# A change to a kernel

A Trainium2 kernel in raw Bass for eight cores. Each change is traced through the code before it is run; then its result is given, and at the end why.

## The inputs

From the reference program:

~~~python
kernel_name = 'mk_seq_preln_d1_jaxref_1024_35d2e1'
def setup_inputs(seed: int = 0):
    np.random.seed(seed)
    _w = jnp.asarray
    def _L0_attn_setup():
        import jax, jax.numpy as jnp
        import numpy as np
        EMBED = 1024
        N_HEAD = 16
        HEAD_DIM = EMBED // N_HEAD
        key = jax.random.key(seed)
        ks = jax.random.split(key, 9)
        def xavier(k, shape, fan_in, fan_out):
            bound = float(np.sqrt(6.0 / (fan_in + fan_out)))
            return jax.random.uniform(k, shape, jnp.float32, -bound, bound)
        x = jax.random.normal(ks[0], (4, 2048, EMBED), jnp.float32)
        wq = xavier(ks[1], (N_HEAD, EMBED, HEAD_DIM), EMBED, HEAD_DIM)
        wk = xavier(ks[2], (N_HEAD, EMBED, HEAD_DIM), EMBED, HEAD_DIM)
        wv = xavier(ks[3], (N_HEAD, EMBED, HEAD_DIM), EMBED, HEAD_DIM)
        bq = jnp.zeros((N_HEAD, 1, HEAD_DIM), jnp.float32)
        bk = jnp.zeros((N_HEAD, 1, HEAD_DIM), jnp.float32)
        bv = jnp.zeros((N_HEAD, 1, HEAD_DIM), jnp.float32)
        bnd = 1.0 / float(np.sqrt(EMBED))
        wo = jax.random.uniform(ks[4], (EMBED, EMBED), jnp.float32, -bnd, bnd)
        bo = jax.random.uniform(ks[5], (EMBED,), jnp.float32, -bnd, bnd)
        return {'x': x, 'wq': wq, 'bq': bq, 'wk': wk, 'bk': bk, 'wv': wv, 'bv': bv, 'wo': wo, 'bo': bo}
    _L0_attn_in = _L0_attn_setup()
    def _L0_ffn_setup():
        import jax, jax.numpy as jnp
        import numpy as np
        D_IN, D_HID = (1024, 4096)
        def _ternary(key, shape):
            return jax.random.randint(key, shape, -1, 2).astype(jnp.float32)
        def _tlin(x, w, s):
            return jnp.einsum('bsi,oi->bso', x, w) * s
        key = jax.random.key(seed)
        ks = jax.random.split(key, 12)
        inv = lambda fan: 1.0 / np.sqrt(fan).astype(np.float32)
        return {'x': jax.random.normal(ks[0], (4, 2048, D_IN), dtype=jnp.float32), 'w1_w': _ternary(ks[1], (D_HID, D_IN)), 'w1_s': jax.random.uniform(ks[2], (D_HID,), dtype=jnp.float32) * inv(D_IN), 'w2_w': _ternary(ks[3], (D_HID, D_IN)), 'w2_s': jax.random.uniform(ks[4], (D_HID,), dtype=jnp.float32) * inv(D_IN), 'h1_w': _ternary(ks[5], (D_HID, D_HID)), 'h1_s': jax.random.uniform(ks[6], (D_HID,), dtype=jnp.float32) * inv(D_HID), 'h2_w': _ternary(ks[7], (D_HID, D_HID)), 'h2_s': jax.random.uniform(ks[8], (D_HID,), dtype=jnp.float32) * inv(D_HID), 'w3_w': _ternary(ks[9], (D_IN, D_HID)), 'w3_s': jax.random.uniform(ks[10], (D_IN,), dtype=jnp.float32) * inv(D_HID)}
    _L0_ffn_in = _L0_ffn_setup()
    _d = {
        "L0_attn_x": _L0_attn_in["x"],
        "L0_attn_wq": _L0_attn_in["wq"],
        "L0_attn_bq": _L0_attn_in["bq"],
        "L0_attn_wk": _L0_attn_in["wk"],
        "L0_attn_bk": _L0_attn_in["bk"],
        "L0_attn_wv": _L0_attn_in["wv"],
        "L0_attn_bv": _L0_attn_in["bv"],
        "L0_attn_wo": _L0_attn_in["wo"],
        "L0_attn_bo": _L0_attn_in["bo"],
        "L0_ffn_w1_w": _L0_ffn_in["w1_w"],
        "L0_ffn_w1_s": _L0_ffn_in["w1_s"],
        "L0_ffn_w2_w": _L0_ffn_in["w2_w"],
        "L0_ffn_w2_s": _L0_ffn_in["w2_s"],
        "L0_ffn_h1_w": _L0_ffn_in["h1_w"],
        "L0_ffn_h1_s": _L0_ffn_in["h1_s"],
        "L0_ffn_h2_w": _L0_ffn_in["h2_w"],
        "L0_ffn_h2_s": _L0_ffn_in["h2_s"],
        "L0_ffn_w3_w": _L0_ffn_in["w3_w"],
        "L0_ffn_w3_s": _L0_ffn_in["w3_s"],
    }
    _x0 = _d["L0_attn_x"]
    _d["L0_attn_x"] = jax.random.normal(jax.random.fold_in(jax.random.key(seed), 1), (8, 2048, 1024), dtype=_x0.dtype)
    del _x0
    return _d
~~~

## The kernel

This version passes the check below. Parts that the changes do not touch are left out, as marked.

~~~python
import itertools
import numpy as np
from contextlib import ExitStack
import concourse.bass as bass
import concourse.mybir as mybir
from concourse.bass_utils import run_bass_kernel_spmd
F32 = mybir.dt.float32
BF16 = mybir.dt.bfloat16
AF = mybir.ActivationFunctionType
ALU = mybir.AluOpType
AX = mybir.AxisListType
B, S, D, H, E, HID = 8, 2048, 1024, 16, 64, 4096
KD = D // 128
# ... lines 14 to 32 left out
def side_items():
# ... lines 34 to 46 left out
    window(OSTART, OSTART + 56, *[("o", m) for m in range(KD)], ("l", 0), ("l", 1))
    return out
def rounds_of(item):
    return 1 if item[0] in ("nk", "nq") else KD
GROUPS = tuple((a, a + 2) for a in range(0, TC, 2))
LANDS = (7, 9, 11, 13, 16, 18.5, 21, 23, 25.5, 28, 33, 36, 38.5, 41, 43.5, 46, 37)
def input_order():
    jobs, users, left, came = {}, {}, {}, {}
    def job(name, eng, us, after, prio, lag):
        jobs[name] = (eng, us, prio, lag)
        left[name] = len(after)
        came[name] = 0.0
        for a in after:
            users.setdefault(a, []).append(name)
    for c in range(TC):
        g = [i for i, (a, b) in enumerate(GROUPS) if a <= c < b][0]
        job(("x", c), "in", 0.0, [], 0, 0.0)
        job(("bn", c), "DVE", 1.6, [("x", c)], (2, c), 0.1)
        job(("nz", c), "ACT", 1.19, [("nw", g)] + ([("tr", c - 4)] if c >= 4 else []), (1, c), 0.1)
        job(("tr", c), "PE", 0.55, [("nz", c)] + ([("kt", c - 2)] if c >= 2 else []), (0, c), 0.2)
        job(("kt", c), "ACT", 0.97, [("tr", c)], (1, c), 0.1)
        job(("v", c), "PE", 1.74, [("kt", c), ("wv", 0)] + ([("kv", c - 2)] if c >= 2 else []), (3, c), 0.2)
        job(("kv", c), "DVE", 0.7, [("v", c)], (3, c), 0.1)
    job(("wv", 0), "in", 0.0, [], 0, 0.0)
    for g, (a, b) in enumerate(GROUPS):
        job(("ve", g), "DVE", 0.2, [("bn", b - 1)], (1, g), 0.1)
        job(("rw", g), "ACT", 0.5, [("ve", g)], (0, g), 0.1)
        job(("nw", g), "DVE", 1.35, [("rw", g)], (0, g), 0.1)
    for x, (w, blk) in enumerate((("k", 0), ("q", 0), ("k", 1), ("q", 1), ("k", 2), ("k", 3))):
        after = [("kt", 4 * blk + 3)] + ([("kq", x - 1 if x == 5 else x - 2)] if x >= 2 else [])
        job(("qk", x), "PE", 1.74, after, (2 if x < 5 else 0, x), 0.2)
        job(("kq", x), "ACT", 0.7, [("qk", x)], (2 if x < 5 else 0, x), 0.1)
    for x, need in enumerate((("kq", 3), ("kq", 3), ("kq", 5))):
        job(("sq", x), "DVE", 0.75, [need] + ([("nm", 0)] if x == 2 else []), (2, 20 + x) if x < 2 else (0, 20), 0.1)
        job(("nm", x), "PE", 0.43, [("sq", x)] + ([("fm", x - 1)] if x else [("kq", 4)]), (1, x), 0.2)
        job(("fm", x), "DVE", 1.5, [("nm", x)], (2, 30 + x) if x < 2 else (0, 30), 0.1)
    soon = [(LANDS[n[1]] if n[0] == "x" else LANDS[TC] if n[0] == "wv" else 0.0, n) for n in jobs if not left[n]]
    ready = {"PE": [], "ACT": [], "DVE": []}
# ... lines 85 to 89 left out
    while ("fm", 2) not in begun:
        for t, n in sorted(y for y in soon if y[0] <= now + 1e-9):
            soon.remove((t, n))
            if jobs[n][0] == "in":
# ... lines 94 to 97 left out
                continue
            ready[jobs[n][0]].append(n)
        if any(t <= now + 1e-9 for t, n in soon):
            continue
# ... lines 102 to 120 left out
def pe_pick(ready, rank, val, now):
    best = None
    for n in ready:
        if n[0] == "S":
            return n
        if n[0] == "V":
            turn = n[2] != val["way"]
            if n[1] != val["next"][n[2]] or (turn and now < val["end"] + TURN - 1e-9):
                continue
# ... lines 130 to 136 left out
def timetable(side, norms, late_values):
# ... lines 138 to 140 left out
    def job(name, eng, us, after, prio, lag=None):
        after = [a for a in after if a is not None]
        eng_of[name], took[name], left[name], rank[name] = eng, us, len(after), prio
        late[name] = {"PE": 0.27, "ACT": 0.08, "DVE": 0.1, "SP": 2.3}[eng] if lag is None else lag
        users.setdefault(name, [])
        for a in after:
            users.setdefault(a, []).append(name)
    for c in late_values:
        job(("vs", c, 0), "PE", 1.75, [("vk", c - 2)] if c - 2 in late_values else [], (1, -50.0 + c))
        job(("vk", c), "DVE", 0.7, [("vs", c, 0)], (0, 0))
    for it in range(NS):
# ... lines 152 to 154 left out
        after = [("E", it - 2) if it >= 2 else None]
        if it % 32 == 0 and (j or h):
            after += [("F", at[("q", j, h)])] + ([("F", at[("k", j, 1)])] if j and not h else [])
        job(("S", it), "PE", 0.216, after, (0, 0))
        after = [("S", it)] + ([("V", it - NPB, 0), ("V", it - NPB, 1)] if it >= NPB else [])
        if it % 32 == 0:
            after += [("M", x) for x in (norms.index(("nq", j, h)), norms.index(("nk", j, 1))) if x >= 3]
        job(("E", it), "ACT", 1.1, after, (1, it))
        after = [("E", it)] + ([("C", I - 1)] if c == 0 and I else [])
        if I == 0 and c in late_values:
            after += [("vk", c)]
        if c == 0 and j == 4 and h == 0:
            after += [("F", at[("v", 7)])]
        for o in range(2):
            job(("V", it, o), "PE", 0.216, after, (1, it + VLAG))
        if c == TC - 1 and I < NB - 1:
            job(("C", I), "DVE", 1.4, [("V", it, 0), ("V", it, 1), ("D", I - 2) if I >= 2 else None], (0, 0))
            job(("DR", I), "SP", 1.1, [("C", I), ("RC", I - 1) if I else None], (0, it))
            job(("RC", I), "DVE", 0.25, [("DR", I)], (1, 0))
            job(("DB", I), "SP", 4.5, [("RC", I), ("D", I - 1) if I else None], (0, it), 4.0)
            job(("D", I), "DVE", 1.4, [("DB", I)], (2, 0))
    total, done = {}, {}
    for x, a, b in side:
        total[a] = total.get(a, 0) + 2 * rounds_of(x) + 6
    for x, (item, a, b) in enumerate(side):
        kind, nr = item[0], rounds_of(item)
        free = ("F", x - 1) if x else None
        want = done.get(a, 0)
        done[a] = want + 2 * nr + 6
        if kind == "l":
            job(("R", x, 0), "PE", 1.0, [free, ("ST", KD - 1)], (1, a))
            job(("F", x), "DVE", 2.2, [("R", x, 0)], (1, 0))
            job(("VA", item[1]), "DVE", 1.0, [("F", x)], (1, 0))
            continue
        for r in range(2 * nr):
            after = ([free] if x else [("vk", c) for c in late_values]) if r == 0 else [("R", x, r - 1)] if r == nr else []
            if kind in ("nk", "nq") and r == 0:
                after += [("Q", norms.index(item))]
            if kind == "o" and r == 0:
                after += [("D", 2 * (8 + NBOTH) - 1)]
            job(("R", x, r), "PE", 0.216, after, (1, a + (b - a) * (want + r + 3) / total[a]))
        last = [("R", x, 2 * nr - 1)]
        if kind in ("q", "k"):
            n = norms.index(("n" + kind,) + item[1:])
            job(("F", x), "DVE", 1.3, last, (1, 0))
            job(("Q", n), "DVE", 0.75, [("F", x)] + ([("R", at[norms[n - 2]], 1)] if n >= 5 else []), (2, 0))
        elif kind == "v":
            job(("F", x), "DVE", 1.4, last, (1, 0))
        elif kind in ("nq", "nk"):
            n = norms.index(item)
            job(("F", x), "DVE", 1.3, last, (1, 0))
# ... lines 206 to 220 stand in the diff
    gate = {n for n in eng_of if n[0] == "R" and n[2] > 0}
    held = set()
    came = {n: 0.0 for n in eng_of}
    soon = [(0.0, n) for n in eng_of if not left[n]]
    val = {"next": [0, 0], "way": 0, "end": -9.0}
    now, n_left, step = 0.0, len(eng_of), {"PE": -1, "ACT": 0}
    while n_left:
        for t, n in [y for y in soon if y[0] <= now + 1e-9]:
            soon.remove((t, n))
            if n in gate:
                held.add(n)
            else:
                ready[eng_of[n]].append(n)
        moved = False
        for e in engines:
            while ready[e] and busy[e] <= now + 1e-9:
                if e == "PE":
                    pick = pe_pick(ready[e], rank, val, now)
                    if pick is None:
                        break
                else:
                    pick = min(ready[e], key=lambda y: (rank[y][0], came[y] if rank[y][0] else 0, rank[y], str(y)))
                ready[e].remove(pick)
                if pick[0] == "S":
                    step["PE"] = pick[1]
                elif pick[0] == "E":
                    step["ACT"] = pick[1]
                else:
                    steps[e][step["PE" if e == "PE" else "ACT"]].append(pick)
                busy[e] = now + took[pick]
                if pick[0] == "V":
                    val["next"][pick[2]] = pick[1] + 1
                    val["way"], val["end"] = pick[2], busy[e]
                n_left -= 1
                moved = True
                for u in users[pick]:
                    left[u] -= 1
                    came[u] = max(came[u], now + took[pick] + late[pick])
                    if not left[u]:
                        soon.append((came[u], u))
                nxt = ("R", pick[1], pick[2] + 1) if pick[0] == "R" else None
                if nxt in gate:
                    gate.remove(nxt)
                    if nxt in held:
# ... lines 265 to 267 left out
        later += [busy[e] for e in engines if ready[e] and busy[e] > now + 1e-9]
        if ready["PE"] and busy["PE"] <= now + 1e-9:
# ... lines 270 to 275 left out
def build_nc():
    nc = bass.Bass("TRN2", target_bir_lowering=False)
    xst = nc.dram_tensor("xst", [128, KD * S], F32, kind="ExternalInput").ap()
# ... lines 279 to 287 left out
    w1_d = nc.dram_tensor("w1", [KH, 128, KD * 128], F32, kind="ExternalInput").ap()
    w2_d = nc.dram_tensor("w2", [KH, 128, KD * 128], F32, kind="ExternalInput").ap()
    h1_d = nc.dram_tensor("h1", [KH, 128, KH * 128], F32, kind="ExternalInput").ap()
    h2_d = nc.dram_tensor("h2", [KH, 128, KH * 128], F32, kind="ExternalInput").ap()
    w3_d = nc.dram_tensor("w3", [KD, 128, KH * 128], F32, kind="ExternalInput").ap()
# ... lines 293 to 296 left out
    s3_d = nc.dram_tensor("s3", [128, KD], F32, kind="ExternalInput").ap()
    out_fm = nc.dram_tensor("out_fm", [128, KD * S], F32, kind="ExternalOutput").ap()
    x2hbm = nc.dram_tensor("x2hbm", [128, KD * S], F32, kind="Internal").ap()
    xn1d = nc.dram_tensor("xn1d", [128, KD * THALF], BF16, kind="Internal").ap()
# ... lines 301 to 310 left out
    s3_sb = nc.alloc_sbuf_tensor("s3_sb", [128, KD], F32)[:]
# ... lines 312 to 333 left out
    lnacc = [at("lnacc0", 159744, 2048, F32), at("lnacc1", 147456, 2048, F32)]
    lnm = [at("lnm0", 81920, 1024, F32), at("lnm1", 159744, 1024, F32)]
    lnv = [at("lnv0", 86016, 1024, F32), at("lnv1", 163840, 1024, F32)]
    lntmp2 = [x[:, 0:1024] for x in lnacc]
    lntmp = [x[:, 1024:2048] for x in lnacc]
# ... lines 339 to 372 left out
    with es:
        s_v = es.enter_context(nc.semaphore("s_v"))
        def vop(v, meth, *a, **kw):
            v.wait_ge(s_v, n["v"])
            getattr(v, meth)(*a, **kw).then_inc(s_v, 1)
            n["v"] += 1
            return n["v"]
        units, blocks = UNITS, BLOCKS
        side = side_items()
        items = [x for x, a, b in side]
        idx_of = {it_: x for x, it_ in enumerate(items)}
        norms = [("nq", 0, 0), ("nk", 0, 0), ("nk", 0, 1)] + [x for x in items if x[0] in ("nq", "nk")]
        norm_no = {x: i for i, x in enumerate(norms)}
        pf_before = [sum(1 for y in items[:x] if y[0] != "o") for x in range(len(items) + 1)]
        first, late_values, late_evictions = input_order()
        steps = timetable(side, norms, late_values)
        rounds_until, seen = {}, {}
        for p in itertools.chain(*steps["PE"]):
            if p[0] == "V":
                seen[p[1]] = seen.get(p[1], 0) + 1
                rounds_until[p[1]] = sum(seen.values())
        wloads = [("k", 0, 2), ("q", 0, 0), ("k", 1, 3), ("q", 1, 1)]
        for j in range(2, 8):
            wloads += [("k", j, 2 + j % 2), ("q", j, j % 2)]
        wloads += [("q4", 5, 0), ("q4", 6, 3)]
        wbuf = {}
        wcnt = [0] * 4
        for w, j, b in wloads:
            wcnt[b] += 1
            wbuf[(w, j)] = (b, 16 * wcnt[b])
        def wkey(w, j, h):
            return ("q4", j) if w == "q" and h == 1 and NBOTH <= j <= 6 else (w, j)
        def last_user(w, j):
            us = [x for x, y in enumerate(items) if y[0] in ("q", "k") and wkey(*y) == (w, j)]
            return max(us) + 1 if us else 0
        def vbase(c, j):
            return (((j // 4) * TC + c) * 4 + j % 4) * 192
        def v_out(c, grp):
            o = vbase(c, 4 * grp)
            return v_sb[:, o:o + 768].rearrange("p (j t e) -> p j t e", t=3, e=64)[:, :, 0:3:2, :]
        def x2p(b, m):
            if b < 2:
                return x2a[b][:, m * 512:(m + 1) * 512]
            return x2b[2 * (b - 2) + m // 4][:, (m % 4) * 512:(m % 4 + 1) * 512]
        sem = {}
        for nm in ("x0", "x1", "x2", "x3", "x4", "x5", "x6", "x7", "bqk", "bv", "cst", "id", "on",
                   "wv0", "wv1", "wo", "wb0", "wb1", "wb2", "wb3", "vone", "bqs",
                   "bst", "bag", "ve", "lnl", "rt", "nw", "ap", "xt", "t", "te", "qp", "qe", "vp", "vev",
# ... lines 421 to 427 stand in the diff
        worder = [m for i in range(NP) for m in (i, i + NP)]
        stages = []
        free = [7, 8]
        cur = dict(zip(("B11", "B22", "T1", "T3", "T4", "T6", "T7"), range(7)))
        g0 = 0
        for hf in range(2):
            stages.append(("w12", hf, dict(cur), list(free), None, None))
            for lay in ("h1", "h2"):
                nxt = {"B11": free[0], "B22": free[1], "T1": cur["T1"], "T3": cur["T3"],
                       "T4": cur["T4"], "T6": cur["B22"], "T7": cur["B11"]}
                stages.append((lay, hf, dict(cur), list(free), nxt, g0))
                free = [cur["T6"], cur["T7"]]
                cur = nxt
                g0 += NP
            stages.append(("w3", hf, dict(cur), list(free), None, g0))
            g0 += NP3
        GH = 2 * NP + NP3
        xn = [mats[7], mats[stages[3][3][0]]]
        xr_o = [stages[3][3][1], stages[7][3][1]]
        lsrc = {"h1": h1_d, "h2": h2_d, "w3": w3_d}
        lsc = {"h1": sh1_sb, "h2": sh2_sb}
        psrc = []
        for lay, hf, ins_, fr, nxt, gb in stages:
            if lay in ("h1", "h2"):
                psrc += [(lay, i, i + NP) for i in range(NP)]
            elif lay == "w3":
                psrc += [(lay, i, i + NP3) for i in range(NP3)]
        SN = {"S5": 0, "S2": 1, "S1": 2, "S6": 3, "S7": 4}
        def ssum(name):
            return wsum[:, SN[name] * 2048:(SN[name] + 1) * 2048]
        def ablk(g, name):
            o = (g % 2) * 8192 + {"A11": 0, "A12": 1, "A21": 2, "A22": 3}[name] * 2048
            return raw[:, o:o + 2048]
        def wslot(idx):
            o = 8192 + 4096 + (idx % 4) * 1024
            return raw[:, o:o + 1024]
        def pt(p):
            o = (p % 2) * 1024
            return btile[:, o:o + 512], btile[:, o + 512:o + 1024]
        def bound(lay, hf):
            return None if lay is None else hf * 2 + (1 if lay == "h2" else 0)
        for nm in ("w1", "w2", "m5", "m2", "m3", "m4", "m1", "m6", "m7",
                   "silu", "y5", "b12", "b21", "b22", "b11",
                   "gate", "t12", "T", "s", "x1s", "ca", "c22", "cb", "c11",
# ... lines 472 to 476 left out
        with nc.psum_tensor("ps_f", [128, 4096], F32) as ps_f:
# ... lines 478 to 480 left out
            def half(c, which):
                o = (c % 2) * 2048 + which * 1024
                return ps_f[:, o:o + 1024]
            def pbank(b):
                return ps_f[:, b * 512:(b + 1) * 512]
            with nc.Block() as blk:
                def xres_load(g, x):
                    b, m = (x % 2, x // 2) if x < 16 else (2 + (x - 16) // 8, x % 8)
                    if x >= 4:
                        g.wait_ge(sem["x2e"], x - 3)
                    g.dma_start(xres[:, (x % 4) * 512:(x % 4 + 1) * 512],
                                xst[:, m * S + b * 512: m * S + (b + 1) * 512]
                                ).then_inc(sem["xr%d" % (x % 4)], 16)
                @blk.gpsimd
                def _(g):
                    def load_w(w, j):
                        b, val = wbuf[(w, j)]
                        src = (wk_d if w == "k" else wq_d)[:, j * 1024:(j + 1) * 1024]
                        g.dma_start(wqk[:, b * 1024:(b + 1) * 1024], src).then_inc(sem["wb%d" % b], 16)
                    def load_v(grp):
                        g.dma_start(wv_sb.rearrange("p (k n c) -> p k n c", n=2, c=512)[:, :, grp, :],
                                    wv_d.rearrange("p (k n c) -> p k n c", n=2, c=512)[:, :, grp, :]
                                    ).then_inc(sem["wv%d" % grp], 16)
                    g.dma_start(ident, ident_c).then_inc(sem["id"], 16)
                    load_w("k", 0)
                    load_w("q", 0)
                    g.dma_start(ones_bf, ones_c).then_inc(sem["on"], 16)
                    g.wait_ge(sem["xt"], 6)
                    load_v(0)
                    g.wait_ge(sem["xt"], 13)
                    load_w("k", 1)
                    load_w("q", 1)
                    load_v(1)
                    content = {b: (w, j) for w, j, b in wloads[:4]}
                    for w, j, b in wloads[4:]:
                        u = last_user(*content[b])
                        if u:
                            g.wait_ge(sem["pd"], u)
                        else:
                            g.wait_ge(sem["qp"], 6)
                        load_w(w, j)
                        content[b] = (w, j)
                        if j in (6, 7) and w != "q4":
                            g.wait_ge(sem["pd"], idx_of[("v", 7)] + 1)
                            g.wait_ge(sem["vp"], TC)
# ... lines 526 to 533 stand in the diff
                        if c >= 8:
                            sy.wait_ge(sem["xt"], c - 7)
                        sy.dma_start(xin(c), xtm_d[c]).then_inc(sem["x%d" % (c % 8)], 16)
                    load_x(0)
                    load_x(1)
                    sy.dma_start(bqs, bq_d).then_inc(sem["bqk"], 16)
                    sy.dma_start(bks, bk_d).then_inc(sem["bqk"], 16)
                    for c in range(2, 8):
                        load_x(c)
                    sy.dma_start(bvrep_sb, bv_d).then_inc(sem["bv"], 16)
                    for c in range(8, TC):
                        load_x(c)
                    for dst, src in ((ones_f, ones_c), (bo_sb, bo_d), (s1_sb, s1_d), (s2_sb, s2_d),
                                     (sh1_sb, sh1_d), (sh2_sb, sh2_d), (s3_sb, s3_d)):
                        sy.dma_start(dst, src).then_inc(sem["cst"], 16)
                    def den_rows(I):
                        sy.wait_ge(sem["ev"], 2 * (I + 1))
                        if I >= 1:
                            sy.wait_ge(sem["rc"], I)
                        sy.dma_start(den[:, 0:4], sE[I % 2][64:65, :]).then_inc(sem["da"], 16)
                        sy.dma_start(den[:, 4:8], sO[I % 2][0:1, :]).then_inc(sem["da"], 16)
                    def den_rep(I):
                        sy.wait_ge(sem["rc"], I + 1)
                        sy.dma_start(dend[2 * I], rden[:, 0:4]).then_inc(sem["db"], 16)
                        sy.dma_start(dend[2 * I + 1], rden[:, 4:8]).then_inc(sem["db"], 16)
                        sy.wait_ge(sem["db"], 32 * (I + 1))
                        if I >= 1:
                            sy.wait_ge(sem["ml"], 2 * I)
                        sy.dma_start(rb[0:64, :], dend[2 * I:2 * I + 1].partition_broadcast(64)
                                     ).then_inc(sem["dc"], 16)
                        sy.dma_start(rb[64:128, :], dend[2 * I + 1:2 * I + 2].partition_broadcast(64)
                                     ).then_inc(sem["dc"], 16)
                    def store_x2(m, b):
                        sy.wait_ge(sem["x2e"], 2 * m + b + 1)
                        sy.dma_start(x2hbm[:, m * S + b * 512: m * S + (b + 1) * 512],
                                     x2p(b, m)).then_inc(sem["st0"], 16)
                    for it in range(NS):
                        for kind, y in steps["SP"][it]:
                            if kind == "DR":
                                den_rows(y)
                            elif kind == "DB":
                                den_rep(y)
                            else:
                                store_x2(y // 2, y % 2)
                    den_rows(NB - 1)
                    den_rep(NB - 1)
                    for x in range(16):
                        b, m = 2 + x // 8, x % 8
                        sy.wait_ge(sem["x2e"], 16 + x + 1)
                        sy.dma_start(x2hbm[:, m * S + b * 512: m * S + (b + 1) * 512],
                                     x2p(b, m)).then_inc(sem["st1"], 16)
                @blk.tensor
                def _(t):
                    def transposes(c):
# ... lines 588 to 593 left out
                        for k in range(KD):
# ... lines 595 to 599 left out
                    def first_qk(x):
# ... lines 601 to 607 left out
                        for k in range(KD):
                            ins = t.matmul(pbank(qk0_bank[x]),
# ... lines 610 to 612 left out
                                           start=(k == 0), stop=(k == KD - 1))
                        ins.then_inc(sem["qp"], 1)
                    def v_chunk(c):
# ... lines 616 to 620 left out
                        for k in range(KD):
                            ins = t.matmul(pbank(6 + c % 2),
# ... lines 623 to 625 left out
                                           start=(k == 0), stop=(k == KD - 1))
# ... lines 627 to 640 left out
                    for kind, x in first["PE"]:
# ... lines 642 to 697 left out
                    def banks_free(x):
                        if x == 0:
                            t.wait_ge(sem["vev"], TC)
                        elif items[x - 1][0] == "o":
                            t.wait_ge(sem["x2e"], 2 * items[x - 1][1] + 2)
# ... lines 703 to 722 left out
                    def side_round(x, r):
                        item = items[x]
                        kind = item[0]
                        if kind == "l":
                            banks_free(x)
                            t.wait_ge(sem["acc1"], 2 * (item[1] + 1))
                            t.wait_ge(sem["cst"], 16 * 7)
                            t.matmul(pbank(6), ones_f, lnacc[0][:, item[1] * 1024: item[1] * 1024 + 512],
                                     start=True, stop=True)
                            t.matmul(pbank(7), ones_f, lnacc[0][:, item[1] * 1024 + 512: item[1] * 1024 + 1024],
                                     start=True, stop=True).then_inc(sem["pd"], 1)
                            return
                        nr = 1 if kind in ("nq", "nk") else KD
# ... lines 736 to 761 left out
                    for it in range(NS):
                        scores(it)
                        for kind, x, r in steps["PE"][it]:
# ... lines 765 to 821 left out
                def ln_mean_var(v, h, b, p0, p1, done_sem):
                    mb = lnm[h][:, b * 512:(b + 1) * 512]
                    vb = lnv[h][:, b * 512:(b + 1) * 512]
                    vop(v, "tensor_scalar_mul", mb, p0, 1.0 / D)
                    vop(v, "tensor_mul", vb, mb, mb)
                    v.wait_ge(s_v, n["v"])
                    v.scalar_tensor_tensor(vb, p1, 1.0 / D, vb, ALU.mult, ALU.subtract).then_inc(done_sem, 1)
                def ln_newton(v, h, ue, y):
                    vop(v, "tensor_mul", ue, ue, y)
                    vop(v, "tensor_mul", ue, ue, y)
                    vop(v, "tensor_scalar", ue, ue, -0.5, 1.5, ALU.mult, ALU.add)
                    vop(v, "tensor_mul", y, y, ue)
                def ln_apply(v, h, m, b, x, done_sem):
                    tmp = lntmp[h][:, (x % 2) * 512:(x % 2 + 1) * 512]
                    vop(v, "tensor_sub", tmp, x2p(2 * h + b, m), lnm[h][:, b * 512:(b + 1) * 512])
                    v.wait_ge(s_v, n["v"])
                    v.tensor_mul(mats[7 + h][:, m * 1024 + b * 512: m * 1024 + (b + 1) * 512], tmp,
                                 lnv[h][:, b * 512:(b + 1) * 512]).then_inc(done_sem, 1)
                @blk.vector
                def _(v):
# ... lines 842 to 906 left out
                    for kind, x in first["DVE"]:
# ... lines 908 to 926 left out
                    v.memset(vones[:, 64:128, 1, :], 1.0).then_inc(sem["vone"], 1)
                    def keep_block(I):
                        v.wait_ge(sem["rnd"], 2 * TC * (I + 1))
                        if I >= 2:
                            v.wait_ge(sem["ml"], 2 * (I - 1))
                        v.tensor_copy(sE[I % 2], pbank(4)).then_inc(sem["ev"], 1)
                        v.tensor_copy(sO[I % 2], pbank(5)).then_inc(sem["ev"], 1)
                    def recip(I):
                        v.wait_ge(sem["da"], 32 * (I + 1))
                        v.reciprocal(rden, den).then_inc(sem["rc"], 1)
                    def divide(I):
                        j, qb = blocks[I]
                        o = j * S + qb * 512
                        v.wait_ge(sem["dc"], 32 * (I + 1))
                        v.tensor_mul(q_sb[0:64, o:o + 512], sE[I % 2][0:64, :], rb[0:64, :]).then_inc(sem["ml"], 1)
                        v.tensor_mul(q_sb[64:128, o:o + 512], sO[I % 2][64:128, :], rb[64:128, :]).then_inc(sem["ml"], 1)
                    def finish(x):
                        item = items[x]
                        kind = item[0]
                        v.wait_ge(sem["pd"], x + 1)
                        if kind in ("q", "k"):
                            kind, j, h = item
                            dst, bias = (q_sb, bqs) if kind == "q" else (k_sb, bks)
                            o = j * S + h * 1024
                            v.tensor_scalar(dst[:, o:o + 1024], ps_f[:, 3072:4096], QS, bias[:, j:j + 1],
                                            ALU.mult, ALU.add).then_inc(sem["pf"], 1)
                        elif kind == "v":
                            ins = None
                            for u in range(2):
                                ins = v.tensor_add(
                                    v_out(2 * item[1] + u, 1),
                                    pbank(6 + u).rearrange("p (j t e) -> p j t e", t=2, e=64),
                                    bvrep_sb[:, 512:1024].rearrange("p (j t e) -> p j t e", t=2, e=64))
                            ins.then_inc(sem["pf"], 1)
                        elif kind == "o":
                            m = item[1]
                            for b in range(2):
                                xs = (2 * m + b) % 4
                                v.wait_ge(sem["xr%d" % xs], 16 * ((2 * m + b) // 4 + 1))
                                v.scalar_tensor_tensor(x2p(b, m), pbank(6 + b), bo_sb[:, m:m + 1],
                                                       xres[:, xs * 512:(xs + 1) * 512], ALU.add, ALU.add
                                                       ).then_inc(sem["x2e"], 1)
                        elif kind == "l":
                            ln_mean_var(v, 0, item[1], pbank(6), pbank(7), sem["pf"])
# ... lines 971 to 994 stand in the diff
                            if kind == "C":
                                keep_block(y)
                            elif kind == "vk":
                                keep_v(y)
                            elif kind == "RC":
                                recip(y)
                            elif kind == "D":
                                divide(y)
                            elif kind == "F":
                                finish(y)
                            elif kind == "Q":
                                made = (norms[y][0][1],) + norms[y][1:]
                                v.wait_ge(sem["pf"], pf_before[idx_of[made] + 1])
                                squares(norms[y])
# ... lines 1009 to 1016 stand in the diff
                                vop(v, "tensor_scalar_add", lntmp2[0][:, y * 512:(y + 1) * 512], vb, LN_EPS)
                                v.wait_ge(s_v, n["v"])
                                v.tensor_scalar_add(vb, vb, LN_EPS).then_inc(sem["va"], 1)
                            elif kind == "RS":
                                v.wait_ge(sem["rl"], 1)
                                ln_newton(v, 0, lntmp2[0], lnv[0])
                            else:
                                ln_apply(v, 0, y // 2, y % 2, y, sem["xn0"])
                    keep_block(NB - 1)
                    def unit(x):
                        b, m = 2 + x // 8, x % 8
                        y = 16 + x
                        v.wait_ge(sem["wp"], x + 1)
                        v.wait_ge(sem["xr%d" % (y % 4)], 16 * (y // 4 + 1))
                        v.scalar_tensor_tensor(x2p(b, m), pbank((6, 7, 4, 5)[x % 4]), bo_sb[:, m:m + 1],
                                               xres[:, (y % 4) * 512:(y % 4 + 1) * 512], ALU.add, ALU.add
                                               ).then_inc(sem["x2e"], 1)
                    def unit_sums(x):
                        b, m = x // 8, x % 8
                        sa = lnacc[1][:, b * 1024: b * 1024 + 512]
                        qa = lnacc[1][:, b * 1024 + 512: b * 1024 + 1024]
                        v.wait_ge(sem["x2e"], 16 + x + 1)
                        if m == 0:
                            vop(v, "tensor_copy", sa, x2p(2 + b, m))
                        else:
                            vop(v, "tensor_add", sa, sa, x2p(2 + b, m))
                        v.wait_ge(sem["sqa"], x + 1)
                        if m >= 1:
                            v.wait_ge(sem["acc1"], 4 + x)
                        sq = sqt[:, (x % 2) * 512:(x % 2 + 1) * 512]
                        if m == 0:
                            v.tensor_copy(qa, sq).then_inc(sem["acc1"], 1)
                        else:
                            v.tensor_add(qa, qa, sq).then_inc(sem["acc1"], 1)
                    for x in range(16):
                        if x == 12:
                            v.wait_ge(sem["st0"], 16 * 16)
                        unit(x)
                        if x == 0:
                            recip(NB - 1)
                        if x == 5:
                            divide(NB - 1)
                        if x >= 1:
                            unit_sums(x - 1)
                        if x == 14:
                            v.wait_ge(sem["l1"], 1)
                            ln_mean_var(v, 1, 0, pbank(2), pbank(3), sem["l1r"])
                    unit_sums(15)
                @blk.scalar
                def _(sc):
                    for x in range(16):
                        b, m = 2 + x // 8, x % 8
                        sc.wait_ge(sem["x2e"], 16 + x + 1)
                        if x >= 2:
                            sc.wait_ge(sem["acc1"], 4 + x - 1)
                        if x == 0:
                            sc.wait_ge(sem["rnd"], 2 * NS)
                        sc.activation(sqt[:, (x % 2) * 512:(x % 2 + 1) * 512], x2p(b, m), AF.Square
                                      ).then_inc(sem["sqa"], 1)
                def ln1_sums(t, b, pb):
                    t.wait_ge(sem["acc1"], 4 + 8 * (b + 1))
                    t.matmul(pbank(pb), ones_f, lnacc[1][:, b * 1024: b * 1024 + 512],
                             start=True, stop=True)
                    t.matmul(pbank(pb + 1), ones_f, lnacc[1][:, b * 1024 + 512: b * 1024 + 1024],
                             start=True, stop=True).then_inc(sem["l1"], 1)
                @blk.tensor
                def _(t):
                    for x in range(16):
# ... lines 1085 to 1090 left out
                        elif x >= 4:
                            t.wait_ge(sem["x2e"], 16 + x - 3)
# ... lines 1093 to 1100 left out
                        ins.then_inc(sem["wp"], 1)
# ... lines 1102 to 1105 left out
                def _(g):
# ... lines 1107 to 1137 left out
                    for hf in range(2):
# ... lines 1139 to 1147 left out
                        if hf == 0:
                            for x in range(16, 24):
                                xres_load(g, x)
# ... lines 1151 to 1153 left out
                        for q in range(4):
                            wtile(hf, hf * 4 * NP + q)
                            if hf == 0:
                                xres_load(g, 24 + 2 * q)
                                xres_load(g, 25 + 2 * q)
                        if hf == 1:
                            top(pg + 1)
                        for q in range(4, 4 * NP):
                            wtile(hf, hf * 4 * NP + q)
                            if hf == 0 and q == 11:
                                g.wait_ge(sem["wp"], 16)
# ... lines 1165 to 1167 left out
                            elif hf == 0 and q == 35:
                                g.wait_ge(sem["x2e"], 32)
# ... lines 1170 to 1175 left out
                def _(sy):
                    sy.wait_ge(sem["ln1"], 16)
# ... lines 1178 to 1226 left out
                def _(t):
# ... lines 1228 to 1237 left out
                    for lay, hf, mi, fr, nxt, gb in stages:
                        if lay == "w12":
                            for q in range(2 * NP):
# ... lines 1241 to 1243 left out
                                elif hf == 0 and q == 1:
                                    t.wait_ge(sem["x2e"], 16 + 14)
                                    ln1_sums(t, 1, 6)
                                    t.wait_ge(sem["x2e"], 32)
# ... lines 1248 to 1252 left out
                                for second in range(2):
# ... lines 1254 to 1257 left out
                                    elif second:
                                        t.wait_ge(sem["l1r"], c + 1)
                                    wt = wslot(idx)
                                    ins = None
                                    for k in range(KD):
                                        for nn in range(2):
                                            ins = t.matmul(
# ... lines 1265 to 1267 left out
                                                start=(k == 0), stop=(k == KD - 1))
                                    ins.then_inc(sem["w2" if second else "w1"], 1)
                            continue
# ... lines 1271 to 1321 left out
                def _(sc):
                    sc.wait_ge(sem["ml"], 2 * NB)
                    for lay, hf, mi, fr, nxt, gb in stages:
                        if lay == "w12":
                            for q in range(2 * NP):
                                c = hf * 2 * NP + q
                                m = worder[q]
                                if hf == 0 and q == 2:
                                    sc.wait_ge(sem["va1"], 2)
                                    sc.activation(lnv[1], lnv[1], AF.Ln).then_inc(sem["lnx"], 1)
                                    sc.wait_ge(sem["lnx"], 2)
                                    sc.activation(lnv[1], lnv[1], AF.Exp, scale=-0.5).then_inc(sem["rl1"], 1)
# ... lines 1334 to 1341 left out
                            continue
                        for i in range(NP3 if lay == "w3" else NP):
# ... lines 1344 to 1350 left out
                            if lay == "w3":
                                continue
# ... lines 1353 to 1383 left out
                def _(v):
# ... lines 1385 to 1408 left out
                    for lay, hf, mi, fr, nxt, gb in stages:
                        if lay == "w12":
                            for q in range(2 * NP):
# ... lines 1412 to 1439 left out
                                if hf == 0 and q == 0:
                                    v.wait_ge(sem["l1"], 2)
                                    ln_mean_var(v, 1, 1, pbank(6), pbank(7), sem["l1r"])
                                    v.wait_ge(sem["l1r"], 2)
                                    v.tensor_scalar_add(lntmp2[1], lnv[1], LN_EPS).then_inc(sem["va1"], 1)
                                    v.wait_ge(sem["va1"], 1)
                                    v.tensor_scalar_add(lnv[1], lnv[1], LN_EPS).then_inc(sem["va1"], 1)
                                elif hf == 0 and q == 2:
                                    v.wait_ge(sem["rl1"], 1)
                                    ln_newton(v, 1, lntmp2[1], lnv[1])
                                elif hf == 0 and 3 <= q < 11:
                                    for b in range(2):
                                        ln_apply(v, 1, q - 3, b, b, sem["ln1"])
                                if lo:
                                    continue
# ... lines 1455 to 1466 left out
                            continue
# ... lines 1468 to 1569 left out
def kernel(**inputs):
# ... lines 1571 to 1581 left out
    wq_st = np.ascontiguousarray(
        wq_m.reshape(KD, 128, NPAIR, 128).transpose(1, 2, 0, 3).reshape(128, 8192))
    wk_st = np.ascontiguousarray(
        wk_m.reshape(KD, 128, NPAIR, 128).transpose(1, 2, 0, 3).reshape(128, 8192))
    wv_st = np.ascontiguousarray(
        wv_m.reshape(KD, 128, D).transpose(1, 0, 2).reshape(128, 8192))
    woT = np.ascontiguousarray(np.asarray(ins["L0_attn_wo"], np.float32).T)
    wo_st = np.ascontiguousarray(
        woT.reshape(KD, 128, KD, 128).transpose(1, 2, 0, 3).reshape(128, 8192))
# ... lines 1591 to 1598 left out
    bo_st = np.ascontiguousarray(np.asarray(ins["L0_attn_bo"], np.float32).reshape(KD, 128).T)
# ... lines 1600 to 1608 left out
    s3_st = np.ascontiguousarray(np.asarray(ins["L0_ffn_w3_s"], np.float32).reshape(KD, 128).T)
    nc = build_nc()
    in_maps = []
    for c in range(B):
        xc = np.ascontiguousarray(
            x[c].T.reshape(KD, 128, S).transpose(1, 0, 2).reshape(128, KD * S))
# ... lines 1615 to 1622 left out
    for c in range(B):
        o = np.asarray(res.results[c]["out_fm"], np.float32)
        outs.append(o.reshape(128, KD, S).transpose(1, 0, 2).reshape(D, S).T)
    return np.ascontiguousarray(np.stack(outs, 0))
~~~

## The check

Each version is built for the chip and then run in the instruction-level simulator with its race detector on. The run must end, and the outputs must be finite and agree with the reference within bounds. A version can fail by a data race, a semaphore race, a deadlock, NaN or inf, wrong values, a read of memory that it has not written, or a refusal by the build. The simulator fills memory that was never written with NaN and refuses most reads of bytes that still belong to an earlier tile. The race detector takes semaphore waits and drains, with what follows from them, as order. Queue order serves between TensorE's matmuls and transposes, except in the row-tile case below; on another engine it does not order a compute instruction's write after an earlier compute instruction's read, whatever the distance. It also counts as data races, when nothing orders them, two engines on one PSUM bank and 32-partition quadrant, reads included; two matmuls from different row tiles of one tiling mode into one bank and quadrant; and two Pool instructions in which different Q7 cores both read or both write the same 16 partitions, the cores being counted from each operand's start partition. A wait on an engine's compute instruction covers its earlier compute instructions. Most reads of SBUF or PSUM bytes last written under another tensor's name are refused, padding included.

## Change 1, to the kernel above

~~~diff
--- before.py
+++ after.py
@@ -206,15 +206,15 @@
             job(("M", n), "DVE", 0.5, [("F", x)], (1, 0))
         else:
             m = item[1]
-            job(("F", x), "DVE", 1.5, last + ([("ST", m - 1)] if m else []), (1, 0))
-            job(("ST", m), "DVE", 4.2 if m else 2.8, [("F", x)], (3, 0))
+            job(("F", x), "DVE", 1.5, last, (1, 0))
+            job(("ST", m), "POOL", 7.2 if m else 4.6, [("F", x)], (0, m), 0.2)
             for y in (2 * m, 2 * m + 1):
                 job(("X", y), "SP", 0.6, [("F", x)], (1, y), 4.0)
     for y in range(16):
         job(("A", y), "DVE", 1.4, [("RS", 0)], (4, y))
     job(("RT", 0), "ACT", 2.4, [("VA", 0), ("VA", 1)], (0, 0), 0.2)
     job(("RS", 0), "DVE", 4.8, [("RT", 0)], (1, 0))
-    engines = ("PE", "ACT", "DVE", "SP")
+    engines = ("PE", "ACT", "DVE", "SP", "POOL")
     ready = {e: [] for e in engines}
     busy = {e: 0.0 for e in engines}
     steps = {e: [[] for _ in range(NS)] for e in engines}
@@ -421,7 +421,7 @@
                    "sq", "n", "rd", "km", "cn",
                    "scx", "exp", "rnd", "ev", "pd", "ab", "pf", "da", "rc", "db", "dc", "ml",
                    "xr0", "xr1", "xr2", "xr3", "x2e", "st0", "st1", "va", "lnx", "rl", "xn0",
-                   "wp", "sqa", "l1", "l1r", "ln1", "acc1", "va1", "rl1"):
+                   "wp", "sqa", "l1", "l1r", "ln1", "acc1", "va1", "rl1", "g"):
             sem[nm] = es.enter_context(nc.semaphore("a_" + nm))
         NP = 16
         NP3 = KD // 2
@@ -526,8 +526,29 @@
                             o = 2048 * (2 * (j - 6) + (w == "q"))
                             g.dma_start(wo_sb[:, o:o + 2048], wo_d[:, o:o + 2048]).then_inc(sem["wo"], 16)
                     g.wait_ge(sem["pd"], idx_of[("q", 7, 1)] + 1)
-                    for x in range(16):
+                    for x in range(4):
                         xres_load(g, x)
+                    def x2_sums(m):
+                        for b in range(2):
+                            sa = lnacc[0][:, b * 1024: b * 1024 + 512]
+                            qa = lnacc[0][:, b * 1024 + 512: b * 1024 + 1024]
+                            y = 6 * m + 3 * b if m < KD - 1 else 6 * m + b
+                            g.wait_ge(sem["x2e"], 2 * m + b + 1)
+                            if m == 0:
+                                g.tensor_copy(sa, x2p(b, m)).then_inc(sem["g"], 1)
+                                g.tensor_mul(qa, x2p(b, m), x2p(b, m)).then_inc(sem["g"], 2)
+                                continue
+                            tmp = lnm[0][:, b * 512:(b + 1) * 512]
+                            g.wait_ge(sem["g"], 6 * m + 3 * b - 3)
+                            g.tensor_mul(tmp, x2p(b, m), x2p(b, m)).then_inc(sem["g"], 1)
+                            g.tensor_add(sa, sa, x2p(b, m)).then_inc(sem["acc1" if m == KD - 1 else "g"], 1)
+                            g.wait_ge(sem["g"], y + 1)
+                            g.tensor_add(qa, qa, tmp).then_inc(sem["acc1" if m == KD - 1 else "g"], 1)
+                    for m in range(KD):
+                        for x in (2 * m + 4, 2 * m + 5):
+                            if x < 16:
+                                xres_load(g, x)
+                        x2_sums(m)
                 @blk.sync
                 def _(sy):
                     def load_x(c):
@@ -971,24 +992,6 @@
                         else:
                             v.reduce_max(nmx[:, norm_no[item]:norm_no[item] + 1], ps_f[:, 3072:4096], axis=AX.X
                                          ).then_inc(sem["pf"], 1)
-                    def x2_sums(m):
-                        for b in range(2):
-                            v.wait_ge(sem["x2e"], 2 * m + b + 1)
-                            sa = lnacc[0][:, b * 1024: b * 1024 + 512]
-                            qa = lnacc[0][:, b * 1024 + 512: b * 1024 + 1024]
-                            if m == 0:
-                                vop(v, "tensor_copy", sa, x2p(b, m))
-                                vop(v, "tensor_mul", qa, x2p(b, m), x2p(b, m))
-                                continue
-                            tmp = lnm[0][:, b * 512:(b + 1) * 512]
-                            vop(v, "tensor_mul", tmp, x2p(b, m), x2p(b, m))
-                            v.wait_ge(s_v, n["v"])
-                            if m < KD - 1:
-                                vop(v, "tensor_add", sa, sa, x2p(b, m))
-                                vop(v, "tensor_add", qa, qa, tmp)
-                            else:
-                                v.tensor_add(sa, sa, x2p(b, m)).then_inc(sem["acc1"], 1)
-                                v.tensor_add(qa, qa, tmp).then_inc(sem["acc1"], 1)
                     v.wait_ge(sem["cst"], 16 * 7)
                     for it in range(NS):
                         for kind, y in steps["DVE"][it]:
@@ -1009,8 +1012,6 @@
                             elif kind == "M":
                                 v.wait_ge(sem["pf"], pf_before[idx_of[norms[y]] + 1])
                                 guard(norms[y])
-                            elif kind == "ST":
-                                x2_sums(y)
                             elif kind == "VA":
                                 v.wait_ge(sem["pf"], pf_before[idx_of[("l", y)] + 1])
                                 vb = lnv[0][:, y * 512:(y + 1) * 512]
~~~

### Trace

1. The diff in order.
 - `timetable`: `("F", x)` for "o" items loses its edge on `("ST", m - 1)`; `("ST", m)` moves to a new engine "POOL" with lag 0.2; `engines` gains "POOL".
 - Semaphore list: "g" is added.
 - Pool block: 4 `xres_load` calls up front instead of 16, then a new `x2_sums(m)` on `g`, with loads 2m+4 and 2m+5 before each. It touches `lnacc[0]`, `lnm[0]`, `x2p(b, m)`, and semaphores g, x2e, acc1.
 - Vector block: `x2_sums` is removed, with its x2e waits, `vop` chain and acc1 increments.
 - Vector dispatch: the "ST" branch is removed.

2. Timetable. `late[name]` looks its engine up only `if lag is None`; ST passes 0.2, so the missing "POOL" key is not touched. `ready`, `busy` and `steps` are built from `engines`, so "POOL" exists in all three. A pick goes to `steps[e][step["ACT"]]`, and `step["ACT"]` starts at 0. Nothing printed reads `steps["POOL"]`, and the Pool code runs m in order 0 to 7 regardless. No "ST" can reach `steps["DVE"]`, so the final `else: ln_apply` does not catch one. `("R", x, 0)` of "l" still follows `("ST", KD - 1)`. Lines 265-275 are partly unseen.

3. Counts on g. For m=0 the increments are +1, +2, +1, +2, giving 1, 3, 4, 6.
 - m=1, b=0: wait 6+0-3 = 3, which covers the copy to sa and the mul to qa of b=0. The mul into tmp gives 7; y = 6, wait 7. The adds give 8 and 9.
 - m=1, b=1: wait 6; mul gives 10; y = 9, wait 10; adds give 11 and 12.
 - m=4, b=0: wait 21, the end of m=3, b=0 (18+3). The mul gives 25; y = 24, wait 25.
 - m=7: g stands at 42. b=0 waits 39, the end of m=6, b=0; mul gives 43; y = 42, wait 43; the adds go to acc1. b=1 waits 42; mul gives 44; y = 42+1 = 43, wait 44.
 Every wait is reachable and names an exact value of a count that one engine raises in program order.

4. Do the Pool hazards all lie behind those waits? tmp of (m, b) is rewritten at m+1 after the wait on the qa add that read it. sa and qa are read and rewritten after the same wait, which covers the earlier sa add too. The qa add waits for the mul that made tmp. The sa add needs nothing from tmp. The Trainium skill says consecutive Pool instructions are no barrier between Q7 cores; here every operand is a column slice over the same 128 partitions, so each core meets its own partitions, and the dependent accesses carry waits as well.

5. Is the input visible? `x2p(b, m)` is written by the Vector instruction whose `x2e` increment is number 2m+b+1, and Pool waits for exactly that. Increments 17 and up come from `unit`, after the loop, and need load 16 and beyond from a later Pool block; waits up to 16 belong to the "o" items in order.

6. The loads could form a cycle: Pool now sits in sums while Vector needs a residual. `xres_load(4)` and `(5)` wait x2e 1 and 2, met by o 0 from loads 0 and 1. o 1 uses loads 2 and 3, already issued. Loads 6 and 7 come after `x2_sums(0)`, which needs only x2e 2, and themselves wait 3 and 4. o 3 needs them, and o 2 needs loads 4 and 5. Last: loads 14 and 15 come at m=5, wait 11 and 12, and o 7 needs them; `x2_sums(4)` before them waits 10. Each Pool wait looks back at least one item, so there is no cycle. Slot x%4 is refilled only after x2e x-3, its reader's own increment.

7. acc1 now has two incrementing engines. Pool gives 1 to 4; Vector gives 5 and up in `unit_sums`. Could a Vector increment satisfy `t.wait_ge(sem["acc1"], 2 * (item[1] + 1))`? Vector reaches `unit_sums(0)` only after `finish` of both "l" items, which wait pd; pd comes from matmuls behind acc1 2 and 4. So Pool's four precede Vector's first. The order holds on every schedule.

8. Which Vector writes now meet Pool accesses across engines? `ln_mean_var(v, 0, 0, ...)` writes `lnm[0]` columns 0-511, tmp of b=0, after pd of l 0, hence after acc1 2; a wait covers Pool's earlier instructions, so tmp there is finished. Pool b=1 may still run, but on columns 512-1023 of lnm and 1024-2047 of lnacc. VA 0 writes `lntmp2[0]` columns 0-511, the sa of b=0, already read by PE before pd. VA 1 writes 512-1023, qa of b=0, also read. `lntmp[0]`, columns 1024-2047, is first used in `ln_apply`, after RS, which follows both VA steps, hence acc1 4. `lnm[1]` and `lnv[1]` share bytes from 159744 with `lnacc[0]` and are written later still.

9. The removed Vector waits on x2e 1 to 16 had also ordered Vector's own later reads of `x2p` in `ln_apply`. The chain pd, PE, acc1 4, Pool, x2e 16 replaces them. The `s_v` count is built at trace time from `n["v"]`, so dropping `vop` calls leaves it consistent.

10. Earlier tenants of bytes 159744 and 81920 are declared in left-out lines. Pool's first write waits x2e 1, which carries what Vector and PE had done by o 0, plus pd of ("q", 7, 1). The old code could write shortly after the same point. The first accesses are writes (`tensor_copy`, `tensor_mul`), so no foreign bytes are read; tmp is likewise written before the qa add reads it.

11. Legality. All Pool operands are SBUF slices, and no PSUM appears. The one unusual item is `.then_inc(sem["g"], 2)`: the Trainium skill states that compute semaphores increment by 1. Whether an increment of 2 on a compute instruction is refused is not settled by the printed lines; the simulated arithmetic of step 3 works with it. A later list that reuses the key "g" would sit in left-out lines and cannot be judged.

12. Weighing. No printed line yields a race, cycle or wrong value. The riskiest new access is Vector's write into `lnm[0]` while Pool still sums; `t.wait_ge(sem["acc1"], 2 * (item[1] + 1))` closes it through pd. The remaining doubts are the increment of 2 and the unseen tenants of the two buffers. The forecast is a pass.

Verdict before the run: it passes the check (chance of passing: 82 in 100).

### Result

The version passed the check. It also gave the right result on a Trainium2 chip.

## Why change 1 passed

A near version deadlocked:

~~~text
DeadlockException: Deadlock detected!
simulate(): machine quiescent with 5 timeline(s) still parked — deadlock:
  Core 0: PL is stuck at I-298 (EventSemaphore, just before kernel.py:546): a_g (Sem173) is 44 and must be >= 46. Everything found on this core that adds to it has run; PL I-296 (TensorTensor, kernel.py:543) is the last in program order.
  Core 0: DVE is stuck at I-10543 (EventSemaphore, just before kernel.py:377): a_pd (Sem146) is 75 and must be >= 76. PE I-7745 (Matmult, kernel.py:753) would add 1, but comes 3 instructions after I-7742, where PE is stuck.
[cut]
~~~

From that version to this one:

~~~diff
--- before.py
+++ after.py
@@ -533,5 +533,5 @@
                             sa = lnacc[0][:, b * 1024: b * 1024 + 512]
                             qa = lnacc[0][:, b * 1024 + 512: b * 1024 + 1024]
-                            y = 6 * m + 3 * b
+                            y = 6 * m + 3 * b if m < KD - 1 else 6 * m + b
                             g.wait_ge(sem["x2e"], 2 * m + b + 1)
                             if m == 0:
@@ -540,8 +540,8 @@
                                 continue
                             tmp = lnm[0][:, b * 512:(b + 1) * 512]
-                            g.wait_ge(sem["g"], y - 3)
+                            g.wait_ge(sem["g"], 6 * m + 3 * b - 3)
                             g.tensor_mul(tmp, x2p(b, m), x2p(b, m)).then_inc(sem["g"], 1)
                             g.tensor_add(sa, sa, x2p(b, m)).then_inc(sem["acc1" if m == KD - 1 else "g"], 1)
-                            g.wait_ge(sem["g"], y + (1 if m == KD - 1 else 2))
+                            g.wait_ge(sem["g"], y + 1)
                             g.tensor_add(qa, qa, tmp).then_inc(sem["acc1" if m == KD - 1 else "g"], 1)
                     for m in range(KD):
~~~

The likeliest break is the count on `g` at m=7, where both adds switch to `acc1` and only the multiply still raises `g`. After m=0 to 6 the count is 42. For b=0 the wait is 39, the multiply gives 43, and y=42 asks for 43. For b=1 the wait is 42, the multiply gives 44, and `y = 6 * m + 3 * b if m < KD - 1 else 6 * m + b` makes y=43, so the wait is 44.

The near version had `y = 6 * m + 3 * b`, hence y=45 and a wait for 46. It counted two b=0 adds that had gone to `acc1`. That is the message: `a_g` is 44 and must be >= 46, after the multiply I-296. The last `qa` add never issues, so `acc1` stops at 3. PE is then likely stuck at the second "l" item's wait for 4, and Vector waits for `pd` 76.

Because y changed, the guard on tmp is now spelled `6 * m + 3 * b - 3`; it keeps 42 for b=1, where the new y less 3 would give 40. The rule comes from the code: a threshold may count only increments sent to that semaphore. Vector's reuse of `lnm[0]` and `lnacc[0]` is held by `t.wait_ge(sem["acc1"], 2 * (item[1] + 1))` through `pd`.

The trace in hindsight. The forecast was right. Step 3 decided it: it ran m=7 separately and found 43 and 44 against waits of 43 and 44, which is exactly where the near version stopped. Steps 7 and 8 close the handover to Vector. Step 10 rested on left-out lines for the earlier tenants of the two buffers, and step 2 partly on left-out lines of the timetable. Step 11 left open `.then_inc(sem["g"], 2)`, since the Trainium skill gives an increment of 1 for compute semaphores; the build and the simulator accepted the 2, and the chip run with it gave the right result.

To carry over. When a loop's last trip sends some increments to a different semaphore, recount every later threshold on the first one for that trip, for each inner index, including the guard that protects the scratch buffer.
